# A change to a kernel

A Trainium2 kernel in raw Bass. Each change is traced through the code before it is run; then its result is given, and at the end why.

## The inputs

From the reference program:

~~~python
kernel_name = 'mk_cond_seq_d2_seqx_r4_4821d2'
~~~

The reference program's inputs, by name, type and shape:

~~~text
x: float32 [8, 512, 256]
cond_256: float32 [8, 64]
L0_cond_norm_w: float32 [256, 64]
L0_cond_up_w: float32 [2048, 256]
L0_cond_down_w: float32 [256, 1024]
L1_cond_attn_gamma_w: float32 [256, 64]
L1_cond_attn_beta_w: float32 [256, 64]
L1_cond_W_q: float32 [256, 256]
L1_cond_W_k: float32 [256, 256]
L1_cond_W_v: float32 [256, 256]
L1_cond_W_o: float32 [256, 256]
L1_cond_attn_alpha_w: float32 [256, 64]
L1_cond_ffn_gamma_w: float32 [256, 64]
L1_cond_ffn_beta_w: float32 [256, 64]
L1_cond_gate_w: float32 [1024, 256]
L1_cond_hidden_w: float32 [1024, 256]
L1_cond_out_w: float32 [256, 1024]
L1_cond_out_b: float32 [256]
L1_cond_ffn_alpha_w: float32 [256, 64]
~~~

## The kernel

This version passes the check below. Parts that the changes do not touch are left out, as marked.

~~~python
import concourse.bass as bass
from concourse import mybir
from contextlib import ExitStack
def cond_seq_kernel(nc, x_tok, xT, condT, vec_wT, up_wT, down_wT, wqT, wkT, wvT, woT, gate_wT, hidden_wT,
                    out_wT, out_b, out):
    f32 = mybir.dt.float32
    f32r = mybir.dt.float32r
    bf16 = mybir.dt.bfloat16
    ALU = mybir.AluOpType
    ACT = mybir.ActivationFunctionType
    AX = mybir.AxisListType
    P = 128
    B = condT.shape[1]
    C = condT.shape[0]
    D = vec_wT.shape[2]
    KD = D // P
    S = xT.shape[0] * P // B
    T = S // P
    FF = down_wT.shape[0]
    KF = FF // P
    NH = gate_wT.shape[1] // P
    HD = 16
    G = 4
    J = 4
    GP = G // 2
# ... lines 26 to 30 left out
    ROWS = 3 * HD
    SROWS = ROWS + 2
    ctx = ExitStack()
    with ctx:
        def sb(stack, name, shape, dt=f32, side="left"):
            return stack.enter_context(nc.sbuf_tensor(name, shape, dt, side=side))
        def sem(name):
            return ctx.enter_context(nc.semaphore(name))
# ... lines 39 to 43 left out
        single = [ctx.enter_context(nc.psum_tensor(f"bank{i}", [P, W], f32)) for i in range(6)]
        raw_pair = ctx.enter_context(nc.psum_tensor("raw_pair", [P, 2, W], f32))
        psum = [s[:] for s in single] + [raw_pair[:, half, :] for half in range(2)]
# ... lines 47 to 51 left out
        gate_w = [sb(ctx, f"gate_w{i}", [P, KD, NH * P], f32r) for i in range(2)]
        hidden_w = [sb(ctx, f"hidden_w{i}", [P, KD, NH * P], f32r) for i in range(2)]
        out_w = [sb(ctx, f"out_w{i}", [P, NH, D], f32r) for i in range(2)]
# ... lines 55 to 57 left out
        wo = [sb(ctx, f"wo{i}", [P, GP, D], f32r) for i in range(2)]
        x_in = sb(ctx, "x_in", [P, T, KD, P])
        xa_part = [sb(ctx, f"xa_part{i}", [P, KD, S], f32r) for i in range(2)]
# ... lines 61 to 69 left out
        o_st = sb(staged, "o_st", [P, GP, D], side="right")
        staged.close()
        q_stack = sb(ctx, "q_stack", [P, 2 * G, S], f32r, side="right")
        k_stack = sb(ctx, "k_stack", [P, 2 * G, S], f32r, side="right")
        split = sb(ctx, "split", [P, 8, S], f32r, side="right")
# ... lines 75 to 82 left out
        out_st = up_st[:, 1, :].rearrange("p (k n) -> p k n", k=NH)
# ... lines 84 to 101 left out
        alpha_stored = sem("alpha_stored")
        down_steps = sem("down_steps")
        mean_summed = sem("mean_summed")
        late = [(q_st, wq, wqT), (k_st, wk, wkT), (v_st, wv, wvT), (o_st, wo, woT),
# ... lines 106 to 117 left out
        up_val_done = sem("up_val_done")
        gelu_done = sem("gelu_done")
        h_done = sem("h_done")
# ... lines 121 to 126 left out
        x1_done = sem("x1_done")
# ... lines 128 to 135 left out
        CREDIT1 = {x_split: 1, x_scaled: 2, gelu_done: 2, h_done: 2, quantised: 1, down_done: 2, x1_done: 4, ms_done: 1, rstd_done: 2, ms2_done: 1,
# ... lines 137 to 140 left out
        ones_ready = sem("ones_ready")
# ... lines 142 to 148 left out
        pair_free = [sem("bank_a_free"), sem("bank_b_free")]
# ... lines 150 to 163 left out
        score_full = sem("score_full")
        exp_done = sem("exp_done")
# ... lines 166 to 191 left out
        CREDIT2 = {pair_free[0]: 1, pair_free[1]: 1, raw_read: 1, exp_done: 1, pv_done: 2, o_read: 1, on_low: 1,
                   shift_loaded: 1, prod_low: 1, q_in_low: 1, f_in_low: 2,
                   x2_done[0]: 1, x2_done[1]: 1, y_done: 2, y_stored[0]: 1, y_stored[1]: 1}
        def credited(s, value):
            return value + CREDIT1.get(s, CREDIT2.get(s, 0))
# ... lines 197 to 221 left out
        gate_bank = psum[0:2]
        val_bank = psum[2:4]
        down_bank = psum[5]
        xn_bank = psum[4]
        UP, TURN, DOWN, NORM, STORE = 1, 3, 3, 4, 5
        STEPS = B * T + STORE
        def load_tile(sp, n):
# ... lines 229 to 237 left out
            if live(n, 0):
                if n > T:
                    sp.wait_ge(x1_done, credited(x1_done, n - T))
                sp.dma_start(xt[:, n % (T + 1), :], x_tok[n // T, n % T * P:(n % T + 1) * P, :]) \
                    .then_inc(xt_loaded[n % (T + 1)], 16)
        def act_tile(act, n):
            def act_gelu(j):
# ... lines 245 to 247 left out
                act.wait_ge(h_done, credited(h_done, 2 * m + j - 1))
                nc.scalar.activation(gelu[:, j, :], gate_bank[j][:], ACT.Gelu, scale=rstd[:, m % 2:m % 2 + 1]) \
                    .then_inc(gelu_done, 1)
            if live(n, NORM):
                m = n - NORM
                act.wait_ge(x1_done, credited(x1_done, m + 1))
# ... lines 254 to 290 left out
        def pool_tile(pool, n):
            if live(n, 0):
                if n >= 2:
                    pool.wait_ge(up_val_done, 2 * n - 2)
# ... lines 295 to 297 left out
                pool.wait_ge(gelu_done, credited(gelu_done, 2 * n - 2))
                pool.wait_ge(h_done, credited(h_done, 2 * n - 2))
# ... lines 300 to 308 left out
        def pe_tile(pe, n):
# ... lines 310 to 320 left out
            def up_gate(j):
                up(j, 0, gate_bank, FF, gelu_done, up_gate_done)
            def up_value(j):
                up(j, 1, val_bank, 0, h_done, up_val_done)
# ... lines 325 to 330 left out
            if live(n, DOWN):
# ... lines 332 to 335 left out
                pe.wait_ge(x1_done, credited(x1_done, m))
# ... lines 337 to 350 left out
        def dve_tile(dve, n):
            if live(n, 0):
                dve.wait_ge(x_scaled, credited(x_scaled, n + 1))
                if n >= 2:
                    dve.wait_ge(up_val_done, 2 * n - 2)
# ... lines 356 to 359 left out
            def gate(j):
                m = n - UP
                dve.wait_ge(up_val_done, 2 * m + j + 1)
                dve.wait_ge(gelu_done, credited(gelu_done, 2 * m + j + 1))
                nc.vector.scalar_tensor_tensor(h[:, j * W:(j + 1) * W], val_bank[j][:],
                                               rstd[:, m % 2:m % 2 + 1], gelu[:, j, :], ALU.mult, ALU.mult) \
                    .then_inc(h_done, 1)
# ... lines 367 to 373 left out
            if live(n, DOWN):
# ... lines 375 to 381 left out
                nc.vector.scalar_tensor_tensor(x1t[:, m % T, :], down_bank[:, 0:D], dequant[:, m % 2:m % 2 + 1],
                                               xt[:, m % (T + 1), :], ALU.mult, ALU.add).then_inc(x1_done, 1)
# ... lines 384 to 388 left out
            if live(n, UP):
                m = n - UP
                gate(1)
                dve.wait_ge(h_done, credited(h_done, 2 * m + 2))
# ... lines 393 to 422 left out
        def store_alphas_sp(sp):
            sp.wait_ge(alpha_done, 3)
            sp.dma_start(alpha_dram, alpha_sb[:].rearrange("b a n -> b (a n)")).then_inc(alpha_stored, 16)
        def load_late_sp(sp, numbers):
            for n in numbers:
# ... lines 428 to 431 left out
                wo_rows = woT.rearrange("(g e j d) n -> e j d g n", g=GP, e=2, j=J)
                for j in range(J):
                    for e in range(2):
                        row = 32 * j + HD * e
                        sp.dma_start(o_st[row:row + HD, :, :], wo_rows[e, j]).then_inc(weight_loaded[n], 16)
# ... lines 437 to 485 left out
        def vector_pe(v, k):
            return nc.tensor.matmul(psum[7][:, (v * KD + k) * B:(v * KD + k + 1) * B],
# ... lines 488 to 493 left out
        def vectors_pe(pe):
# ... lines 495 to 500 left out
            for v in range(2):
                last = nc.tensor.matmul(psum[6][0:B, v * D:(v + 1) * D], cond_sb[:], vec_w[:, 5 + v, :],
                                        start=True, stop=True)
            last.then_inc(vectors_done, 1)
        def mean_pe(pe):
            pe.wait_ge(consts_ready, 4)
            pe.wait_ge(down_steps, 1)
            nc.tensor.matmul(psum[5][:, 0:1], ones[:], absum[:], start=True, stop=True).then_inc(mean_summed, 1)
        def vectors_view():
            return psum[7][:, 0:5 * KD * B].rearrange("p (v b) -> p b v", b=B)
# ... lines 511 to 518 left out
        def alphas_dve(dve):
            dve.wait_ge(vectors_done, 3)
            dve.wait_ge(small_loaded, 16 * 2)
            nc.vector.tensor_copy(alpha_sb[:, 0:2, :], psum[6][0:B, :].rearrange("b (a n) -> b a n", a=2)) \
# ... lines 523 to 535 left out
        def down_mean_dve(dve):
            dve.wait_ge(mean_summed, 1)
            nc.vector.tensor_scalar(mean[:], psum[5][:, 0:1], 1.0 / (FF * D), 1e-5, ALU.mult, ALU.max) \
# ... lines 539 to 552 left out
        def phase1_program(eng, tile_step, before):
            for n in range(STEPS):
                before(eng, n)
                tile_step(eng, n)
        PIECES = [(n, part) for n in range(7) for part in range((1, 1, 1, 1, 4, 4, 4)[n])]
        def pieces_at(n):
            return [i for i in range(len(PIECES)) if n == (3 + i if i < 2 else 5 + (i - 2) // 2)]
# ... lines 560 to 566 stand in the diff
        def before_sp(sp, n):
            if n == 1:
                load_up_sp(sp)
            elif n == 2:
                load_down_sp(sp)
                load_late_sp(sp, (0, 1, 2, 3))
            elif n == 3:
                sp.wait_ge(up_low, len(CHUNKS))
                load_late_sp(sp, (4, 5))
            elif n == T + 2:
                sp.wait_ge(down_steps, 6)
                load_late_sp(sp, (6,))
            elif n == 2 * T:
                store_alphas_sp(sp)
            elif n == XA_AT:
                for s in range(2):
                    sp.wait_ge(xa_stored[s], credited(xa_stored[s], 2 * 16))
                load_xa_sp(sp, 0)
            elif n == XA_NEXT_AT:
                for s in range(2):
# ... lines 587 to 592 stand in the diff
                    sp.wait_ge(pair_free[w], credited(pair_free[w], 1))
                    stack_dma(sp, 0, w, half, r)
        def before_act(act, n):
            if n == 0:
                load_small_act(act)
            elif n == 1:
                for i in range(len(CHUNKS)):
                    up_high_act(act, i)
            for i in pieces_at(n):
                late_high_act(act, i)
            if n == SPLIT_AT:
                split_xa_act(act, 0)
            for w in range(2):
                if n == QK_AT[w] + 1:
# ... lines 607 to 614 stand in the diff
        def before_pool(pool, n):
            if n == 0:
                constants_pool(pool)
            for i in pieces_at(n - 1):
                late_low_pool(pool, i)
# ... lines 620 to 625 stand in the diff
        def before_pe(pe, n):
            if n == 0:
                scale_pe(pe)
            elif n == 4:
                vectors_pe(pe)
            for w in range(2):
                if n == QK_AT[w]:
                    pe.wait_ge(par_ready, 2)
                    pe.wait_ge(alpha_done, 3)
                    qk_pe(pe, 0, 0, w, 0, psum[6 + w])
                if n == HALF_AT:
# ... lines 637 to 652 stand in the diff
            elif n == 1:
                for i in range(len(CHUNKS)):
                    up_low_dve(dve, i)
            elif n == STORE:
                vectors_dve(dve)
                alphas_dve(dve)
            for w in range(2):
# ... lines 660 to 675 stand in the diff
        x1_in = sb(ctx, "x1_in", [P, T, D])
        xf_part = [sb(ctx, f"xf_part{i}", [P, KD, S], f32r) for i in range(2)]
        x2 = sb(ctx, "x2", [P, T, D])
        o_sb = sb(ctx, "o_sb", [P, S])
        o_tok = sb(ctx, "o_tok", [P, S])
        o_pair = sb(ctx, "o_pair", [P, S])
        inv_sum = sb(ctx, "inv_sum", [P, S // 32, 1])
# ... lines 683 to 687 left out
        score_bank = psum[0:3]
        ab = psum[3:5]
        o_bank = psum[5]
        SOFTMAX_SCALE = HD ** -0.5
# ... lines 692 to 694 left out
        HALVES = 2 * G * T
        SHIFTS = 8 * 16
        STACK = 12 * 16
        RESERVED = NH - 2
        def staging(m, w, early=False):
            if m == 0 or early:
                return split[:, 2 + w, :], split[:, 6 + w, :]
            return hid[0][:, RESERVED + w, :], hid[1][:, RESERVED + w, :]
        PROJECTION = [(a, m, k) for k in range(KD) for a, m in PARTS]
        def qk_pe(pe, c, m, w, use, bank=None):
            bank = ab[w] if bank is None else bank
            pe.wait_ge(q_in_low, credited(q_in_low, c + 1))
            pe.wait_ge(pair_free[w], credited(pair_free[w], use))
# ... lines 708 to 712 left out
        def qk_act(act, m, w, use, bank=None, early=False):
# ... lines 714 to 717 left out
        def qk_dve(dve, m, w, n, bank=None, early=False):
# ... lines 719 to 721 left out
            nc.vector.scalar_tensor_tensor(low, bank[:], SOFTMAX_SCALE if w == 0 else 1.0, high.bitcast(f32),
                                           ALU.mult, ALU.subtract).then_inc(pair_free[w], 1)
        def stack_dma(eng, m, w, half, r, early=False):
            part = ((0, 0, 1), (0, 1, 0))[w][r]
            eng.dma_start((q_stack, k_stack)[w][64 * half + r:64 * half + ROWS:ROWS // HD, G * m:G * m + G, :]
                          .bitcast(f32), staging(m, w, early)[part][64 * half:64 * half + 64, :].bitcast(f32)) \
                .then_inc(stacked[m], 16)
        def stack_sp(sp, m, uses, scores=None, all_rows=False, early=False):
            for w in range(2):
                sp.wait_ge(pair_free[w], credited(pair_free[w], uses[w] + 1))
                if scores is not None:
                    sp.wait_ge(score_full, scores)
                for r in range(ROWS // HD - (2 if w == 1 and not all_rows else 0)):
                    for half in range(2):
                        stack_dma(sp, m, w, half, r, early)
        def stack_act(act, m, half, use, scores=None):
            act.wait_ge(pair_free[1], credited(pair_free[1], use + 1))
            if scores is not None:
                act.wait_ge(score_full, scores)
            for r in range(ROWS // HD - 2, ROWS // HD):
                stack_dma(act, m, 1, half, r)
        def v_pe(pe, c, m, use):
            pe.wait_ge(q_in_low, credited(q_in_low, c + 1))
            pe.wait_ge(pair_free[m], credited(pair_free[m], use))
# ... lines 746 to 751 left out
        def v_act(act, c, m, use):
            act.wait_ge(pv_done, credited(pv_done, c * 16))
            act.wait_ge(pair_full[m], use + 1)
            nc.scalar.activation(v_ext[:, m * HALF:(m + 1) * HALF, :, 0:HD],
                                 ab[m][:].rearrange("p (t h d) -> p t h d", t=HALF, d=HD), ACT.Copy) \
                .then_inc(pair_free[m], 1)
# ... lines 758 to 801 left out
        def shift_dma(eng, g, part, i):
# ... lines 803 to 805 left out
            eng.dma_start(dst[:, :, :, i, :].bitcast(f32), shift_rows[first:first + J * T, :]) \
                .then_inc(shift_loaded, 16)
        def shift_sp(sp, b, g, blocks=P // 32):
            sp.wait_ge(shift_turned, b * G + (g + 1))
            for part in range(2):
                for i in range(blocks):
                    shift_dma(sp, g, part, i)
# ... lines 813 to 832 left out
        def values_pe(pe, b, g, kt, v_use=None):
            if v_use is not None:
                m = kt // HALF
                pe.wait_ge(pair_free[m], credited(pair_free[m], v_use[m] + 1))
# ... lines 837 to 839 left out
            for j in range(J):
                last = nc.tensor.matmul(o_bank[32 * j:32 * j + HD + 1, :], v_ext[:, kt, J * g + j, :],
# ... lines 842 to 847 left out
        def sums_dve(dve, b, g):
# ... lines 849 to 851 left out
            nc.vector.transpose(o_tok[:], o_bank[:]).then_inc(o_read, 1)
        def divide_dve(dve, b, g):
            blocks = o_tok[:].rearrange("p (q d) -> p q d", d=32)
            dve.wait_ge(o_read, credited(o_read, b * G + (g + 1)))
            nc.vector.reciprocal(inv_sum[:], blocks[:, :, HD:HD + 1]).then_inc(norm_steps, 1)
            dve.wait_ge(norm_steps, b * (2 * G) + (2 * g + 1))
            pairs = o_pair[:].rearrange("p (q e d) -> p q e d", e=2, d=HD)
            nc.vector.tensor_tensor(pairs[:, :, g % 2, :], blocks[:, :, 0:HD],
                                    inv_sum[:].broadcast_to([P, S // 32, HD]), ALU.mult).then_inc(norm_steps, 1)
        def turn_dve(dve, b, gp):
            dve.wait_ge(norm_steps, b * (2 * G) + (4 * gp + 4))
            dve.wait_ge(on_low, credited(on_low, b * GP + gp))
            nc.vector.transpose(o_sb[:], o_pair[:]).then_inc(on_done, 1)
        def normalise_act(act, b, gp, wo_use=None):
            act.wait_ge(on_done, b * GP + (gp + 1))
            if wo_use is not None:
                act.wait_ge(pair_free[1], credited(pair_free[1], wo_use + 1))
            nc.scalar.activation(split[:, gp, :], o_sb[:], ACT.Copy).then_inc(on_high, 1)
        def normalise_pool(pool, b, gp):
            pool.wait_ge(on_high, b * GP + (gp + 1))
# ... lines 872 to 879 left out
        def wo_pe(pe, c, t, use):
            m = t // HALF
            if t == 0:
                pe.wait_ge(on_low, credited(on_low, c * GP + GP))
            if t % HALF == 0:
                pe.wait_ge(pair_free[m], credited(pair_free[m], use))
            steps = [(a, wp, gp) for gp in range(GP) for a, wp in PARTS]
            for i, (a, wp, gp) in enumerate(steps):
                last = nc.tensor.matmul(ab[m][:, (t % HALF) * D:(t % HALF + 1) * D],
                                        split[:, 4 * a + gp, t * P:(t + 1) * P], wo[wp][:, gp, :],
# ... lines 890 to 892 left out
        def wo_dve(dve, c, m, use):
# ... lines 894 to 896 left out
            nc.vector.tensor_tensor(by_tiles(scratch[m]), bank_view(m),
                                    aalpha[:].unsqueeze(1).broadcast_to([P, HALF, D]), ALU.mult) \
                .then_inc(pair_free[m], 1)
        def x2_dve(dve, c, m, use, rows=None):
# ... lines 901 to 903 left out
            dve.wait_ge(pair_free[m], credited(pair_free[m], use + 1))
# ... lines 905 to 919 left out
        def scaled_wo_pool(pool, step):
            halves_of = [x_in[:, 2 * n:2 * n + 2, :, :].rearrange("p t k n -> p t (k n)") for n in range(2)]
            scale = aalpha[:].unsqueeze(1).broadcast_to([P, GP, D])
            if step < 2:
                pool.wait_ge(aalpha_loaded, B * 16)
                nc.gpsimd.tensor_tensor(halves_of[step], wo[step][:].bitcast(f32), scale, ALU.mult) \
                    .then_inc(alpha_product, 1)
            elif step == 2:
                pool.wait_ge(alpha_product, 2)
                nc.gpsimd.tensor_tensor(halves_of[0], halves_of[0], halves_of[1], ALU.add).then_inc(alpha_product, 1)
            else:
                pool.wait_ge(scaled_high, 1)
                nc.gpsimd.tensor_tensor(wo[1][:], halves_of[0], wo[0][:].bitcast(f32), ALU.subtract) \
                    .then_inc(scaled_low, 1)
        def scaled_wo_act(act):
            act.wait_ge(alpha_product, 3)
            nc.scalar.activation(wo[0][:], x_in[:, 0:2, :, :].rearrange("p t k n -> p t (k n)"), ACT.Copy) \
# ... lines 937 to 958 left out
        def xf_pe(pe, c, use, normed=None):
            pe.wait_ge(xn3_done, 2 * c + 2)
            for k in range(KD):
                pe.wait_ge(pair_free[k], credited(pair_free[k], use[k]))
# ... lines 963 to 968 left out
        def xf_dve(dve, c, use, splits):
# ... lines 970 to 972 left out
            nc.vector.tensor_scalar(x_in[:, :, 0, :], ab[0][:].rearrange("p (t n) -> p t n", t=T),
                                    affine[:, 0:1], affine[:, KD:KD + 1], ALU.mult, ALU.add).then_inc(pair_free[0], 1)
        def xf_act(act, c, use, splits):
# ... lines 976 to 982 left out
            nc.scalar.activation(x_in[:, :, 1, :], ab[1][:].rearrange("p (t n) -> p t n", t=T), ACT.Identity,
                                 bias=affine[:, KD + 1:KD + 2], scale=affine[:, 1:2]).then_inc(pair_free[1], 1)
        def xf_pool(pool, c, use, order):
            for k in order:
                pool.wait_ge(pair_free[k], credited(pair_free[k], use[k] + 1))
# ... lines 988 to 990 left out
        def work_bank(n, f, spare):
            return psum[n] if spare and f % 2 == 1 else ab[n]
        def hidden_pe(pe, c, n, f, use, spare=False):
            order = (0, 1) if spare else (1, 0)
            pe.wait_ge(f_in_high, KD * (c + 1))
            pe.wait_ge(pair_free[n], credited(pair_free[n], use + (max(f - 1, 0) if spare else f)))
# ... lines 997 to 1003 left out
        def gate_act(act, c, f, use, spare=False):
            act.wait_ge(pair_full[0], use + (f + 1))
            if f > 0:
                act.wait_ge(pair_free[1], credited(pair_free[1], use + f))
            nc.scalar.activation(scratch[0][:], work_bank(0, f, spare)[:], ACT.Tanh, scale=0.5).then_inc(tanh_done, 1)
        def gate_dve(dve, c, f, spare=False):
            dve.wait_ge(tanh_done, c * NH + (f + 1))
            nc.vector.scalar_tensor_tensor(scratch[0][:], scratch[0][:], 1.0, work_bank(0, f, spare)[:], ALU.add, ALU.mult) \
                .then_inc(pair_free[0], 1)
        def product_dve(dve, c, f, use, spare=False):
            dve.wait_ge(pair_free[0], credited(pair_free[0], use + (f + 1)))
            dve.wait_ge(prod_low, credited(prod_low, c * NH + f))
            dve.wait_ge(pair_full[1], use + (f + 1))
            nc.vector.scalar_tensor_tensor(scratch[1][:], scratch[0][:], 0.5, work_bank(1, f, spare)[:], ALU.mult, ALU.mult) \
                .then_inc(pair_free[1], 1)
        def product_act(act, c, f, use, staged):
            if f == RESERVED:
                act.wait_ge(stacked[1], staged * STACK)
            act.wait_ge(pair_free[1], credited(pair_free[1], use + (f + 1)))
            nc.scalar.activation(hid[0][:, f, :], scratch[1][:], ACT.Copy).then_inc(prod_high, 1)
        def product_pool(pool, c, f):
            pool.wait_ge(prod_high, c * NH + (f + 1))
            nc.gpsimd.tensor_tensor(hid[1][:, f, :], scratch[1][:], hid[0][:, f, :].bitcast(f32), ALU.subtract) \
                .then_inc(prod_low, 1)
        def out_pe(pe, c, t, half, use):
            m = t // HALF
            if half == 0 and t % HALF == 0:
                pe.wait_ge(pair_free[m], credited(pair_free[m], use))
            pe.wait_ge(prod_low, credited(prod_low, c * NH + NH // 2 * (half + 1)))
            steps = [(a, wp, f) for f in range(NH) for a, wp in PARTS]
            n = len(steps) // 2
            for i in range(half * n, half * n + n):
                a, wp, f = steps[i]
                last = nc.tensor.matmul(ab[m][:, (t % HALF) * D:(t % HALF + 1) * D], hid[a][:, f, t * P:(t + 1) * P],
# ... lines 1038 to 1040 left out
        def out_dve(dve, c, m, use):
            dve.wait_ge(fscale_loaded, (c + 1) * 16)
            dve.wait_ge(prod_low, credited(prod_low, c * NH + NH))
            dve.wait_ge(pair_full[m], use + 1)
            nc.vector.tensor_tensor(by_tiles(scratch[m]), bank_view(m),
                                    fscale[:].unsqueeze(1).broadcast_to([P, HALF, D]), ALU.mult).then_inc(pair_free[m], 1)
        def out_pool(pool, c, m, use):
            pool.wait_ge(x2_biased, c + 1)
            pool.wait_ge(pair_free[m], credited(pair_free[m], use + 1))
# ... lines 1050 to 1055 stand in the diff
            return {"xf": 6, "ffn": 8, "out": 24} if following else {"xf": 7, "ffn": 9, "out": 25}
        def plan(ffn, following):
            table = [[] for _ in range(HALVES)]
            if ffn:
# ... lines 1060 to 1070 stand in the diff
                at_h = stages(following)
                table[at_h["xf"]] = [("xf",)]
                for f in range(NH):
                    table[at_h["ffn"] + 2 * f] = [("gate", f)]
                    table[at_h["ffn"] + 2 * f + 1] = [("hidden", f)]
                for n, pieces in enumerate(OUT_PIECES if following else OUT_PIECES[:LAST_PIECES]):
                    table[at_h["out"] + n] = [("out", t, half) for t, half in pieces]
            return table
        def uses(ffn, following):
            order = ["qk1"] * ffn + ["v"] + ["wo"] * ffn + ["qk0"] * (following > 0) + ["xf"] * ffn
            at = {stage: (n, n) for n, stage in enumerate(order)}
            n = len(order)
            at["hidden"] = n
            at["out"] = n + NH
            return at, (n + NH + 1 if ffn else n)
# ... lines 1086 to 1093 stand in the diff
            for i in range(FILL):
                nc.tensor.matmul(ab[1][:], wo[0][:, i % GP, 0:P], wo[1][:, 0:2, :].rearrange("p g n -> p (g n)"),
                                 start=(i == 0), stop=(i == FILL - 1))
        def fill_last_pe(pe, h, u, at):
            if h == LAST_FILLS[0]:
                pe.wait_ge(pair_free[0], credited(pair_free[0], u + at["wo"][0] + 1))
            for i in range(LAST_FILL):
                nc.tensor.matmul(ab[0][:], wo[0][:, i % GP, 0:P], wo[1][:, 0:2, :].rearrange("p g n -> p (g n)"),
                                 start=(i == 0), stop=(i == LAST_FILL - 1))
        def fill_pe(pe, h, u, at, count):
            if h == FILL_FIRST:
                pe.wait_ge(pair_free[0], credited(pair_free[0], u + at["v"][0] + 1))
            if h == FILL_NEXT:
                pe.wait_ge(pair_free[0], credited(pair_free[0], u + at["qk0"][0] + 1))
            for i in range(count):
                nc.tensor.matmul(ab[0][:], wo[0][:, i % GP, 0:P], wo[1][:, 0:2, :].rearrange("p g n -> p (g n)"),
                                 start=(i == 0), stop=(i == count - 1))
        BEFORE = 2
# ... lines 1112 to 1114 left out
        def excursion_pe(pe, b, h, ffn, following):
            g, kt = h // 2 // T, h // 2 % T
            rb, rg, e = raw_at(b, h + AHEAD)
            raws = following or h + AHEAD < RAWS * G
            for x in range(2):
                score_pe(pe, b, g, kt, 2 * (h % 2) + x)
                if raws and ffn:
# ... lines 1122 to 1138 stand in the diff
                if not following and h in LAST_FILLS:
                    fill_last_pe(pe, h, u, at)
                for p in table[h]:
                    if p[0] == "qk":
                        qk_pe(pe, b if p[1] == 1 else b + 1, p[1], p[2], u + at[f"qk{p[1]}"][p[2]])
                    elif p[0] == "v":
                        v_pe(pe, b, p[1], u + at["v"][p[1]])
                    elif p[0] == "wo":
                        wo_pe(pe, b - 1, p[1], u + at["wo"][p[1] // HALF])
                    elif p[0] == "xf":
                        xf_pe(pe, b - 1, both(u, at["xf"]))
                    elif p[0] == "out":
# ... lines 1151 to 1159 stand in the diff
                    if p[0] == "gate":
                        gate_act(act, b - 1, p[1], u + at["hidden"])
                    elif p[0] == "qk" and p[1:] != (1, 0):
                        if not ffn and p[2] == 0:
                            act.wait_ge(stacked[1], STACK)
                        qk_act(act, p[1], p[2], u + at[f"qk{p[1]}"][p[2]])
                for x in range(2):
                    exp_act(act, b, g, kt, 2 * (h % 2) + x)
                for p in done:
                    if p[0] == "hidden":
                        product_act(act, b - 1, p[1], u + at["hidden"], b + 1)
                        if not following and p[1] == 3:
                            scaled_wo_act(act)
                if ffn and h == 0:
# ... lines 1174 to 1182 stand in the diff
                for m in range(2):
                    if ffn and h == WO_AT + 1 + m:
                        squares_act(act, b - 1, m)
                if ffn and h == WO_AT + 3:
                    normed_act(act, b - 1)
                if ffn and h == at_h["xf"]:
                    xf_act(act, b - 1, both(u, at["xf"]), b + 2 if following else b + 1)
                if not ffn and h % RAWS == RAWS - 3:
# ... lines 1191 to 1199 stand in the diff
                    if p in (("qk", 1, 1), ("qk", 0, 1)):
                        qk_dve(dve, p[1], 1, 4 * b + (2 if p[1] == 1 else 4))
                    elif p[0] == "wo" and p[1] % HALF == HALF - 1:
                        wo_dve(dve, b - 1, p[1] // HALF, u + at["wo"][p[1] // HALF])
                        if p[1] == T - 1:
                            x2_dve(dve, b - 1, 1, u + at["wo"][1])
                    elif p[0] == "hidden":
                        product_dve(dve, b - 1, p[1], u + at["hidden"])
                    elif p[0] == "out" and p[1] % HALF == HALF - 1 and p[2] == 1:
# ... lines 1209 to 1212 left out
                if h < HALVES and (following or h + AHEAD < RAWS * G):
# ... lines 1214 to 1220 left out
                if ffn and h == WO_AT + 1:
                    x2_dve(dve, b - 1, 0, u + at["wo"][0])
                if ffn and h == WO_AT + 3:
                    normed_dve(dve, b - 1)
                if ffn and h == at_h["xf"] + 1:
                    xf_dve(dve, b - 1, both(u, at["xf"]), b + 2 if following else b + 1)
                for p in done:
                    if p[0] == "gate":
                        gate_dve(dve, b - 1, p[1])
                    elif p == ("qk", 0, 0):
                        qk_dve(dve, 0, 0, 4 * b + 4)
                if h < HALVES and h % 8 == 0 and (g > 0 or ffn):
                    sums_dve(dve, *last_of(b, g))
                if h == 0 and ffn:
                    divide_dve(dve, *last_of(b, g))
                if ffn and h == 0:
                    qk_dve(dve, 1, 0, 4 * b + 2)
                if h == 0 and ffn:
                    turn_dve(dve, b - 1, GP - 1)
                if h % 8 == 1 and g > 0:
# ... lines 1241 to 1247 stand in the diff
                done = table[h - 1] if h > 0 else []
                if ffn and h == 1:
# ... lines 1250 to 1256 stand in the diff
                if ffn and h == at_h["xf"]:
                    xf_pool(pool, b - 1, both(u, at["xf"]), (1, 0))
                    bias_pool(pool, b - 1)
                for p in done:
                    if p[0] == "hidden":
                        product_pool(pool, b - 1, p[1])
                        if not following and p[1] < 4:
                            scaled_wo_pool(pool, p[1])
                    elif p[0] == "out" and p[1] % HALF == HALF - 1 and p[2] == 1:
                        out_pool(pool, b - 1, p[1] // HALF, u + at["out"])
# ... lines 1267 to 1270 left out
            sp.dma_start(fbias[:], alpha_dram[c, 2 * D:3 * D].partition_broadcast(P)).then_inc(fbias_loaded, 16)
        def sp_fscale(sp, c):
            sp.wait_ge(y_done, credited(y_done, 2 * c))
            sp.dma_start(fscale[:], alpha_dram[c, D:2 * D].partition_broadcast(P)).then_inc(fscale_loaded, 16)
        def sp_store(sp, c):
            for m in range(2):
# ... lines 1277 to 1283 stand in the diff
            blocks = P // 32 if ffn else P // 64
            shift_sp(sp, b, 1, blocks)
            if ffn:
                sp.wait_ge(f_in_low, credited(f_in_low, b * KD))
            sp_x1(sp, b)
            if following > 1:
                sp.wait_ge(q_in_low, credited(q_in_low, b + 2))
                load_xa_sp(sp, b + 2)
            if ffn:
                sp.wait_ge(x2_biased, b)
            sp_fbias(sp, b)
            shift_sp(sp, b, 2, blocks)
            if following:
                stack_sp(sp, 0, both(u, at["qk0"]), b * 64 + 32)
            if ffn:
                sp_fscale(sp, b - 1)
            shift_sp(sp, b, 3, blocks)
            if following:
                shift_sp(sp, b + 1, 0, blocks)
            if ffn:
                sp_store(sp, b - 1)
        END = BEFORE + USES_FIRST + (B - 2) * USES_LOOP + uses(True, 0)[1]
        LAST_OUT = BEFORE + USES_FIRST + (B - 2) * USES_LOOP + uses(True, 0)[0]["out"]
# ... lines 1307 to 1314 stand in the diff
            for t in range(T):
                sp.wait_ge(x1_stored[t], credited(x1_stored[t], B * 16))
        def sp_after(sp):
            sp_fscale(sp, B - 1)
            for t in range(T):
# ... lines 1320 to 1326 left out
        def act_after(act):
            normalise_act(act, B - 1, GP - 1)
            for m in range(2):
                squares_act(act, B - 1, m, x1_in, (o_tok, o_pair)[m])
            normed_act(act, B - 1, x1_in, last_normed_rows)
            xf_act(act, B - 1, (END, END), B)
            for f in range(NH):
                gate_act(act, B - 1, f, END + 1, True)
# ... lines 1335 to 1342 stand in the diff
            xf_pool(pool, B - 1, (END, END), (1,))
            bias_pool(pool, B - 1, x1_in)
            for f in range(NH):
# ... lines 1346 to 1355 stand in the diff
                a, wp = part
                last = nc.tensor.matmul(LAST_WO_BANKS[t][:, 0:D], split[:, 4 * a + gp, t * P:(t + 1) * P], wo[wp][:, gp, :],
                                        start=(gp == 0 and part == PARTS[0]), stop=(gp == GP - 1 and part == PARTS[-1]))
                if gp == GP - 1 and part == PARTS[-1]:
                    last.then_inc(last_wo_full, 1)
# ... lines 1361 to 1367 left out
        def fill_last(pe, count):
            for i in range(count):
                nc.tensor.matmul(psum[2][:], wo[0][:, i % GP, 0:P], wo[1][:].rearrange("p g n -> p (g n)"),
                                 start=(i == 0), stop=(i == count - 1))
        def last_out_pe(pe, t, half):
            pe.wait_ge(prod_low, credited(prod_low, (B - 1) * NH + NH // 2 * (half + 1)))
            steps = [(a, wp, f) for f in range(NH) for a, wp in PARTS]
            n = len(steps) // 2
            for i in range(half * n, half * n + n):
                a, wp, f = steps[i]
                last = nc.tensor.matmul(LAST_BANKS[t][:, 0:D], hid[a][:, f, t * P:(t + 1) * P], out_w[wp][:, f, :],
# ... lines 1379 to 1381 left out
        def first_hidden_pe(pe, c, use):
            pe.wait_ge(f_in_high, KD * (c + 1))
            for n in range(2):
                pe.wait_ge(pair_free[n], credited(pair_free[n], use))
# ... lines 1386 to 1395 left out
        def pe_after(pe):
            pe.wait_ge(raw_read, credited(raw_read, B * RAWS * G))
            pe.wait_ge(pair_free[0], credited(pair_free[0], END))
            pe.wait_ge(exp_done, credited(exp_done, B * 64 - 2))
            pe.wait_ge(scaled_low, 1)
            pe.wait_ge(on_low, credited(on_low, (B - 1) * GP + 1))
# ... lines 1402 to 1407 left out
            pe.wait_ge(on_high, B * GP)
            for part in PARTS[:2]:
                last_wo_pe(pe, GP - 1, part)
            pe.wait_ge(on_low, credited(on_low, B * GP))
            last_wo_pe(pe, GP - 1, PARTS[2])
# ... lines 1413 to 1418 left out
            for f in range(1, NH):
                for n in range(2):
                    hidden_pe(pe, B - 1, n, f, END + 1, True)
            for half in range(2):
                for t in range(T):
# ... lines 1424 to 1431 stand in the diff
            scaled = (o_tok, o_pair)[t % 2][:, 0:D]
            nc.vector.tensor_tensor(scaled, LAST_BANKS[t][:, 0:D], fscale[:], ALU.mult).then_inc(out_scaled, 1)
            dve.wait_ge(x2_biased, B)
            dve.wait_ge(out_scaled, t + 1)
            nc.vector.tensor_tensor(x1_in[:, t, :], x1_in[:, t, :], scaled, ALU.add).then_inc(out_added, 1)
        def last_split_dve(dve):
            dve.wait_ge(on_high, B * GP)
            nc.vector.tensor_tensor(split[:, 4 + GP - 1, :], o_sb[:], split[:, GP - 1, :].bitcast(f32), ALU.subtract) \
                .then_inc(on_low, 1)
        def last_xf_dve(dve):
            dve.wait_ge(pair_free[0], credited(pair_free[0], END + 1))
# ... lines 1443 to 1445 left out
        def dve_after(dve):
# ... lines 1447 to 1455 left out
            last_xf_dve(dve)
            for f in range(NH):
                gate_dve(dve, B - 1, f, True)
                product_dve(dve, B - 1, f, END + 1, True)
            for t in range(T):
# ... lines 1461 to 1467 stand in the diff
                batch(eng, B - 2 + n, BEFORE + USES_FIRST + (B - 3 + n) * USES_LOOP, True, 1 - n)
            after(eng)
        with nc.Block() as block:
            @block.sync
            def _(sp):
                phase2_program(sp, sp_before, sp_batch, sp_after)
            @block.scalar
            def _(act):
                phase2_program(act, act_before, act_batch, act_after)
            @block.gpsimd
            def _(pool):
                phase2_program(pool, pool_before, pool_batch, pool_after)
            @block.tensor
            def _(pe):
                phase2_program(pe, pe_before, pe_batch, pe_after)
            @block.vector
            def _(dve):
                phase2_program(dve, dve_before, dve_batch, dve_after)
# ... lines 1486 to 1516 left out
~~~

## The check

Each version is built for the chip and then run in the instruction-level simulator with its race detector on. The run must end, and the outputs must be finite and agree with the reference within bounds. A version can fail by a data race, a semaphore race, a deadlock, NaN or inf, wrong values, a read of memory that it has not written, or a refusal by the build. The simulator fills memory that was never written with NaN and refuses most reads of bytes that still belong to an earlier tile.

## Change 1, to the kernel above

~~~diff
--- before.py
+++ after.py
@@ -560,7 +560,7 @@
         XA_AT, SPLIT_AT, ONES_AT, QK_AT, STACK_AT = 11, 13, (15, 16), (16, 17), 19
         RAWS_AT, XA_NEXT_AT = 23, 17
         HALF_AT, HALF_BANK = B * T + DOWN - 1, (psum[3], psum[2])
-        DRAIN_FILL = 6
+        EARLY, SHIFT_AT = 3, B * T
         def raws_before(n):
             return (n - RAWS_AT,) if 0 <= n - RAWS_AT < AHEAD else ()
         STACK_SP = [(0, half, r) for half in range(2) for r in range(ROWS // HD)] + [(1, half, 0) for half in range(2)]
@@ -587,6 +587,9 @@
                     sp.wait_ge(xa_stored[s], credited(xa_stored[s], 4 * 16))
                 sp.wait_ge(q_in_low, credited(q_in_low, 1))
                 load_xa_sp(sp, 1)
+            elif n == SHIFT_AT:
+                sp.wait_ge(alpha_stored, 16)
+                shift_sp(sp, 0, 0)
             elif 0 <= n - STACK_AT < 4:
                 sp.wait_ge(stack_ones, 2)
                 for w, half, r in STACK_SP[2 * (n - STACK_AT):2 * (n - STACK_AT) + 2]:
@@ -607,8 +610,12 @@
                     act.wait_ge(alpha_stored, 16)
                     qk_act(act, 0, w, 0, psum[6 + w])
                 if n == HALF_AT + w:
+                    if w == 0:
+                        act_batch(act, 0, BEFORE, False, 2, (0,))
                     act.wait_ge(stacked[0], STACK)
                     qk_act(act, 1, w, 1, HALF_BANK[w], True)
+            if HALF_AT < n < HALF_AT + EARLY:
+                act_batch(act, 0, BEFORE, False, 2, (n - HALF_AT,))
             if n in (STACK_AT, STACK_AT + 1):
                 act.wait_ge(stack_ones, 2)
                 stack_act(act, 0, n - STACK_AT, 0)
@@ -620,6 +627,9 @@
             for k in range(KD):
                 if n == SPLIT_AT + 1 + k:
                     split_first_pool(pool, k)
+            if n == HALF_AT:
+                pool.wait_ge(up_val_done, 2 * B * T)
+                nc.gpsimd.memset(v_ext[:, :, :, HD:HD + 1], 1.0).then_inc(ones_ready, 1)
             for half in range(2):
                 if n == ONES_AT[half]:
                     nc.gpsimd.memset(k_stack[:, G * half:G * (half + 1), :].bitcast(f32), 1.0).then_inc(stack_ones, 1)
@@ -637,16 +647,15 @@
                     if w == 0:
                         pe.wait_ge(gelu_done, credited(gelu_done, 2 * B * T))
                         pe.wait_ge(h_done, credited(h_done, 2 * B * T))
+                        pe_batch(pe, 0, BEFORE, False, 2, (0,))
                     qk_pe(pe, 0, 1, w, 1, HALF_BANK[w])
-            if n > HALF_AT:
-                drain_fill_pe(pe)
+            if HALF_AT < n < HALF_AT + EARLY:
+                if n == HALF_AT + 1:
+                    pe.wait_ge(pair_free[1], credited(pair_free[1], 2))
+                pe_batch(pe, 0, BEFORE, False, 2, (n - HALF_AT,))
             for e in raws_before(n):
                 for half in (1, 0):
                     raw_pe(pe, *raw_at(0, e), half)
-        def drain_fill_pe(pe):
-            for i in range(DRAIN_FILL):
-                nc.tensor.matmul(psum[0][:], wo[0][:, i % GP, 0:P], wo[1][:, 0:2, :].rearrange("p g n -> p (g n)"),
-                                 start=(i == 0), stop=(i == DRAIN_FILL - 1))
         def before_dve(dve, n):
             if n == 0:
                 scale_dve(dve)
@@ -660,16 +669,22 @@
                 if n == QK_AT[w] + 1:
                     qk_dve(dve, 0, w, 0, psum[6 + w])
                 if n == HALF_AT + w:
+                    if w == 0:
+                        dve_batch(dve, 0, BEFORE, False, 2, (0,))
                     qk_dve(dve, 1, w, 2, HALF_BANK[w], True)
+            if HALF_AT < n < HALF_AT + EARLY:
+                if n == HALF_AT + 1:
+                    nc.vector.memset(o_bank[:], 0.0)
+                dve_batch(dve, 0, BEFORE, False, 2, (n - HALF_AT,))
             for e in raws_before(n):
                 b, g, r = raw_at(0, e)
                 maximum_dve(dve, b, g, r)
                 if r == RAWS - 1:
                     shift_dve(dve, b, g)
         phase1.close()
-        hid = [sb(ctx, f"hid{i}", [P, NH, S], f32r) for i in range(2)]
         v_ext = sb(ctx, "v_ext", [P, T, G * J, HD + 1])
         probs = sb(ctx, "probs", [P, 2 * J, S])
+        hid = [sb(ctx, f"hid{i}", [P, NH, S], f32r) for i in range(2)]
         aalpha = sb(ctx, "aalpha", [P, D])
         fscale = sb(ctx, "fscale", [P, D])
         fbias = sb(ctx, "fbias", [P, D])
@@ -1050,6 +1065,7 @@
             nc.gpsimd.tensor_tensor(halves(x2, m), halves(x2, m), by_tiles(scratch[m]), ALU.add).then_inc(y_done, 1)
         WO_AT = 2
         QK0_AT, TO_STACK = (4, 5), 16
+        V_FIRST, QK0_FIRST = (1, 3), (7, 9)
         OUT_PIECES = ([(0, 0)], [(2, 0)], [(0, 1)], [(1, 0)], [(1, 1)], [(2, 1)], [(3, 0)], [(3, 1)])
         LAST_PIECES = 5
         def stages(following):
@@ -1060,11 +1076,11 @@
                 table[0] = [("qk", 1, 0), ("qk", 1, 1)]
                 table[1] = [("v", 0), ("v", 1)]
             else:
-                table[0] = [("v", 0)]
-                table[1] = [("v", 1)]
+                for m in range(2):
+                    table[V_FIRST[m]] = [("v", m)]
             if following:
                 for w in range(2):
-                    table[QK0_AT[w]] = [("qk", 0, w)]
+                    table[(QK0_AT if ffn else QK0_FIRST)[w]] = [("qk", 0, w)]
             if ffn:
                 table[WO_AT] = [("wo", 0), ("wo", 1)]
                 table[WO_AT + 1] = [("wo", 2), ("wo", 3)]
@@ -1086,8 +1102,8 @@
         def both(u, stage):
             return tuple(u + n for n in stage)
         FILL = 3
-        LONG_FILLS = {6: 2, 20: 7}
-        FILL_FIRST, FILL_NEXT = 3, QK0_AT[1] + 1
+        LONG_FILLS = {20: 7}
+        FILL_FIRST, FILL_NEXT = V_FIRST[1] + 2, QK0_FIRST[1] + 2
         LAST_FILLS, LAST_FILL = (4, 5, 6), 2
         def fill_behind_pe(pe, u, at):
             pe.wait_ge(pair_free[1], credited(pair_free[1], u + at["xf"][1] + 1))
@@ -1122,17 +1138,22 @@
                     raw_pe(pe, rb, rg, e, 1 - x)
                 elif raws:
                     raw_half_pe(pe, rb, rg, e, 1 - x, h)
-        def pe_batch(pe, b, u, ffn, following):
+        def pe_batch(pe, b, u, ffn, following, hs=None):
             table, at = plan(ffn, following), uses(ffn, following)[0]
-            for h in range(HALVES):
+            for h in hs or range(HALVES):
+                if h == HALVES:
+                    break
                 excursion_pe(pe, b, h, ffn, following)
-                if not ffn and h == 1:
+                if not ffn and h == 2:
+                    pe.wait_ge(x1_done, credited(x1_done, B * T))
+                    pe.wait_ge(ones_ready, 1)
+                if not ffn and h == V_FIRST[1]:
                     pe.wait_ge(xa_done, credited(xa_done, B * T))
                 n = h // 2
                 if h % 2 == 0 and (n > 0 or ffn):
                     pb, pg = last_of(b, n // T) if n % T == 0 else (b, n // T)
                     values_pe(pe, pb, pg, (n - 1) % T, both(u, at["v"]) if n in (1, 1 + HALF) else None)
-                if not ffn and not table[h] and (h % 2 == 1 or h in LONG_FILLS):
+                if not ffn and h >= EARLY and not table[h] and (h % 2 == 1 or h in LONG_FILLS):
                     fill_pe(pe, h, u, at, LONG_FILLS.get(h, FILL))
                 if ffn and following and h == stages(following)["xf"] + 1:
                     fill_behind_pe(pe, u, at)
@@ -1151,9 +1172,11 @@
                         out_pe(pe, b - 1, p[1], p[2], u + at["out"])
                     else:
                         hidden_pe(pe, b - 1, 0 if p[0] == "gate" else 1, p[1], u + at["hidden"])
-        def act_batch(act, b, u, ffn, following):
+        def act_batch(act, b, u, ffn, following, hs=None):
             table, at, at_h = plan(ffn, following), uses(ffn, following)[0], stages(following)
-            for h in range(HALVES):
+            for h in hs or range(HALVES):
+                if h == HALVES:
+                    break
                 g, kt = h // 2 // T, h // 2 % T
                 done = table[h - 1] if h > 0 else []
                 for p in done:
@@ -1174,9 +1197,10 @@
                     qk_act(act, 1, 0, u + at["qk1"][0])
                 if ffn and h == 1:
                     normalise_act(act, b - 1, GP - 1)
-                if h in (1, 2):
-                    v_act(act, b, h - 1, u + at["v"][h - 1])
-                if following and h == 2:
+                for m in range(2):
+                    if h == (1 + m if ffn else V_FIRST[m] + 1):
+                        v_act(act, b, m, u + at["v"][m])
+                if following and h == (2 if ffn else V_FIRST[1] + 1):
                     split_xa_act(act, b + 1)
                 if g == 2 and h % 8 == 2:
                     normalise_act(act, b, 0, u + at["wo"][1] if ffn else None)
@@ -1191,9 +1215,9 @@
                     shift_act(act, *raw_at(b, h - 1 + AHEAD)[:2])
                 if following and h in (TO_STACK, TO_STACK + 1):
                     stack_act(act, 0, h - TO_STACK, u + at["qk0"][1], b * 64 + 32)
-        def dve_batch(dve, b, u, ffn, following):
+        def dve_batch(dve, b, u, ffn, following, hs=None):
             table, at, at_h = plan(ffn, following), uses(ffn, following)[0], stages(following)
-            for h in range(HALVES + 1):
+            for h in hs or range(HALVES + 1):
                 g = h // 2 // T
                 done = table[h - 1] if h > 0 else []
                 for p in done:
@@ -1241,7 +1265,7 @@
                     divide_dve(dve, b, g - 1)
                 if h % 8 == 2 and g == 2:
                     turn_dve(dve, b, 0)
-        def pool_batch(pool, b, u, ffn, following):
+        def pool_batch(pool, b, u, ffn, following, hs=None):
             table, at, at_h = plan(ffn, following), uses(ffn, following)[0], stages(following)
             for h in range(HALVES + 1):
                 g = h // 2 // T
@@ -1250,7 +1274,7 @@
                     normalise_pool(pool, b - 1, GP - 1)
                 if g == 2 and h % 8 == 2:
                     normalise_pool(pool, b, 0)
-                if following and h == 2:
+                if following and h == (2 if ffn else V_FIRST[1] + 1):
                     split_xa_pool(pool, b + 1)
                 if ffn and h == WO_AT + 3:
                     rstd_pool(pool, b - 1)
@@ -1277,7 +1301,7 @@
                 sp.wait_ge(y_done, credited(y_done, 2 * c + (m + 1)))
                 sp.dma_start(out[c, m * HALF * P:(m + 1) * HALF * P, :].rearrange("(t p) n -> p t n", p=P),
                              halves(x2, m)).then_inc(y_stored[m], 16)
-        def sp_batch(sp, b, u, ffn, following):
+        def sp_batch(sp, b, u, ffn, following, hs=None):
             at = uses(ffn, following)[0]
             if ffn:
                 stack_sp(sp, 1, both(u, at["qk1"]), all_rows=True)
@@ -1307,8 +1331,6 @@
         LAST_BANKS = (psum[2], psum[5], psum[6], psum[7])
         def sp_before(sp):
             phase1_program(sp, load_tile, before_sp)
-            sp.wait_ge(alpha_stored, 16)
-            shift_sp(sp, 0, 0)
             stack_sp(sp, 1, (1, 1), all_rows=True, early=True)
             for s in range(2):
                 sp.wait_ge(xa_stored[s], credited(xa_stored[s], B * T // 2 * 16))
@@ -1335,8 +1357,6 @@
                 product_act(act, B - 1, f, END + 1, B)
         def pool_before(pool):
             phase1_program(pool, pool_tile, before_pool)
-            pool.wait_ge(x1_done, credited(x1_done, B * T))
-            nc.gpsimd.memset(v_ext[:, :, :, HD:HD + 1], 1.0).then_inc(ones_ready, 1)
         def pool_after(pool):
             rstd_pool(pool, B - 1)
             out_pool(pool, B - 2, 1, LAST_OUT)
@@ -1346,10 +1366,6 @@
                 product_pool(pool, B - 1, f)
         def pe_before(pe):
             phase1_program(pe, pe_tile, before_pe)
-            pe.wait_ge(gelu_done, credited(gelu_done, 2 * B * T))
-            pe.wait_ge(h_done, credited(h_done, 2 * B * T))
-            pe.wait_ge(pair_free[1], credited(pair_free[1], 2))
-            pe.wait_ge(x1_done, credited(x1_done, B * T))
         LAST_WO_BANKS = (psum[6], psum[7], psum[3], psum[1])
         def last_wo_pe(pe, gp, part):
             for t in range(T):
@@ -1424,8 +1440,6 @@
                     last_out_pe(pe, t, half)
         def dve_before(dve):
             phase1_program(dve, dve_tile, before_dve)
-            nc.vector.memset(o_bank[:], 0.0)
-            dve.wait_ge(ones_ready, 1)
         def last_out_dve(dve, t):
             dve.wait_ge(fscale_loaded, B * 16)
             dve.wait_ge(out_full, t + 1)
@@ -1461,7 +1475,7 @@
                 last_out_dve(dve, t)
         def phase2_program(eng, before, batch, after):
             before(eng)
-            batch(eng, 0, BEFORE, False, 2)
+            batch(eng, 0, BEFORE, False, 2, range(EARLY, HALVES + 1))
             with eng.Fori(0, B - 3) as i:
                 batch(eng, i + 1, i * USES_LOOP + (BEFORE + USES_FIRST), True, 2)
             for n in range(2):
~~~

### Trace

**Step 1. Hunks in order.**
- Constants: `DRAIN_FILL` goes; `EARLY, SHIFT_AT = 3, B * T`.
- `before_sp`: `shift_sp(sp, 0, 0)` moves to n = `SHIFT_AT` (shift rows, `shift_loaded`).
- `before_act`, `before_pe`, `before_dve`: trips h = 0, 1, 2 of batch 0 run at n = `HALF_AT`, +1, +2 (banks 0-3, 5-7, `probs`, `v_ext`).
- `before_pool`: the ones memset of `v_ext` moves to `HALF_AT`, behind `up_val_done`.
- The drain fills on `psum[0]` go. The `o_bank` memset moves to `HALF_AT + 1`.
- Allocation: `v_ext`, `probs` now precede `hid`.
- `plan`: v at h = 1, 3 and qk0 at 7, 9 in batch 0; fill constants follow.
- `pe/act/dve_batch` take `hs`; PE waits move to h == 2 and h == 3; `v_act` and `split_xa` move to match.
- `pe_before`, `pool_before` and `dve_before` lose their waits, `sp_before` its `alpha_stored` wait; `phase2_program` passes `range(EARLY, HALVES + 1)`.

**Step 2. Trip coverage.** `STEPS = B*T + 5` and `HALF_AT = B*T + 2`, so n = B\*T+2, +3, +4 are the last three steps, giving h = 0, 1, 2. The batch resumes at h = 3. PE and ACT break at `h == HALVES`; DVE still runs h = HALVES. `hs` = (0,) is a non-empty tuple, so `hs or range(...)` keeps it. Pool and SP ignore `hs`: they run their whole first batch once. Pool's printed actions at h < 3 need `ffn`, apart from the split, now at 4. No trip is doubled or lost.

**Step 3. Score banks against phase 1.** `score_bank = psum[0:3]` coincides with `gate_bank` and `val_bank[0]`. Could h = 0 overwrite a gate or value still being read? PE first waits for `gelu_done` and `h_done` at `2 * B * T`: every gelu has read its gate bank and every gate product its value bank. Closed for h = 0.

At n = HALF_AT+1, `qk_pe` for w = 1 writes `psum[2]`, which scores may use. `pe.wait_ge(pair_free[1], credited(pair_free[1], 2))` comes before h = 1, and `qk_dve` w = 1 gives that increment after its read of the bank. For h = 0 the rotation is in left-out lines. If x = 0, 1 take banks 0, 1, then `psum[2]` and `psum[3]` are untouched; in any case h = 0 precedes `qk_pe` w = 1 by a step.

**Step 4. Does that wait deadlock?** It needs DVE and ACT to reach n = HALF_AT+1. ACT at HALF_AT needs the scores of h = 0 and the qk bank, both issued by PE before its tile of that step. DVE needs the raw product of h = 0, also issued. Their tile steps at HALF_AT need at most PE's work in `pe_tile(HALF_AT)`, on DVE the down product for m = B\*T-1, and that tile precedes the wait. No edge points forward.

**Step 5. Shift at SP.** Scores of h = 0 need the shifts of (0, 0). `shift_sp` at n = B\*T issues 2 parts × 4 blocks = 8 DMAs, equal to `SHIFTS = 8 * 16`. It waits for `shift_turned` 1, produced in DVE's step with `r == RAWS - 1` of group 0. The numbers fit RAWS = 8: `RAWS * G` against HALVES = 32 with T = 4. Group 0 then ends at n = 23 + 7 = 30. With B = 8, SHIFT_AT is 32. B is `condT.shape[1]`, and `cond_256` is [8, 64], so B is 8. Can the blocked SP starve DVE's step 30? All token tiles (n < B\*T) were issued earlier, and `alpha_stored` was started at n = 2\*T. The elif values 11, 17, 19..22 do not equal 32. Closed under these sizes.

**Step 6. `v_ext` ones and placement.** `T * G*J * (HD+1) * 4` = 4 × 16 × 17 × 4 = 4352 bytes; `probs` is 8 × 512 × 4 = 16384. These 20736 bytes now start at the base of the memory released by `phase1.close()`. Does anything of phase 1 still live there? The memset waits only for `up_val_done >= 2 * B * T`. That frees buffers whose last reader is the up product. The exp writes to `probs` follow `score_full` from PE scores, which follow all ups and the gelu/h waits. The phase-1 allocation order is left out, so the tenant is not visible. If the up weights stand first, the wait is exact; no printed line contradicts this. The total size is unchanged, so `aalpha` onward keeps its place.

**Step 7. `hid` moved up.** Its first write is the qk1 staging of batch 1 or `product_act`, after all of phase 1 on ACT. PE has by then passed x1 and xa waits, and SP has passed `x1_stored`, `xa_stored` before stacking into later batches. Nothing early touches `hid`: early qk m = 1 uses `split` through `early=True`. Closes as far as printed.

**Step 8. `o_bank` is `down_bank`.** The last down read is in `dve_tile(HALF_AT)` for m = B\*T-1; the memset follows on the same DVE queue at HALF_AT+1. It has no increment. What orders it before `values_pe` at h = 2? DVE's next work is the maximum of trip h = 1, which frees the raw pair. PE's raw product in h = 2 reuses that pair before `values_pe`. The raw wait itself is left out; its count form shows in `credited(raw_read, B * RAWS * G)`, one per raw. ScalarE/VectorE/GpSimdE queues are strict FIFO, as the Trainium skill's "PSUM — Partial Sum Buffer" states. `x1_done` at h = 2 adds the down read. Issue order alone is not completion, but the later increment comes from an instruction on that FIFO writing after the memset. This is the thinnest chain, and no contradiction appears.

**Step 9. v products.** v0 at h = 1 writes `ab[0] = psum[3]`, with `use` = 2 + 0: it waits for `pair_free[0]` 2, that is, `qk_dve` m = 1, w = 0 has read `psum[3]`. v1 at h = 3 writes `psum[4] = xn_bank`; `xa_done >= B * T` is waited for at `h == V_FIRST[1]`. `v_act` runs at h = 2 and 4. `values_pe` at h = 2 (n = 1) needs `pair_free[0]` 3, given by ACT's h = 2 after its exps; those scores are issued by PE's excursion before `values_pe`. At h = 6 it needs `pair_free[1]` 3 from h = 4. `ones_ready` is waited for at h = 2 by PE, the reader. No cycle.

**Step 10. Split and qk0.** `split_xa_act` at h = 4 follows `v_act` m = 1, which waited for `pair_full[1]`, so both v products have read `xa_part`. Pool splits at 4. `qk_pe` c = 1 at h = 7 waits for `q_in_low`. `qk_act` at h = 8 waits for `stacked[1]` = STACK before overwriting `split` staging; 12 DMAs from `stack_sp(..., all_rows=True, early=True)` supply it.

**Step 11. Fills.** First fill h = 5: waits for v0's evacuation of `ab[0]`. h = 7 and 9 have table entries, so no fill comes between qk0 w = 0 and h = 11, where FILL_NEXT waits for its read. The removed key 6 leaves no unguarded fill.

**Step 12. Weighing.** No certain fault is found. The riskiest access is the early ones memset into reused phase-1 memory, closed by `pool.wait_ge(up_val_done, 2 * B * T)` provided up weights stand at the base. The unsignalled `o_bank` memset is second, closed through the raw reuse. Should it fail, a data race on one of these would be first. The forecast is a pass.

Verdict before the run: it passes the check (chance of passing: 80 in 100).

### Result

The version passed the check.

## Why change 1 passed

A near version failed with a data race:

~~~text
PsumBankConflict: PSUM bank conflict (core 0): Activation READ(bank1) and the earlier PE WRITE(bank1) both use PSUM bank 1, partitions 0-31, and nothing orders them: the earlier instruction is PE instruction #1417 and engine Activation is only synchronized with PE instructions through #1415.
Prior Instruction I-5280 :  PE Matmult wait:S[exp_done]>=R[PE_tmp_5260] out=[dt.float32@bank1_set:[[512, 128], [1, 512]]] in=[dt.float32r@q_stack_set+262144:[[4096, 50], [1, 512]], dt.float32r@k_stack_set+262144:[[4096, 50], [1, 128]]] start_tensor_calc=True stop_tensor_calc=True tile_size=(64, 128) tile_position=(64, 0)  update:S[score_full]++1
[cut]
~~~

From that version to this one:

~~~diff
--- before.py
+++ after.py
@@ -1176,4 +1176,6 @@
             table, at, at_h = plan(ffn, following), uses(ffn, following)[0], stages(following)
             for h in hs or range(HALVES):
+                if h == HALVES:
+                    break
                 g, kt = h // 2 // T, h // 2 % T
                 done = table[h - 1] if h > 0 else []
~~~

The easiest break was the trip count of batch 0. `phase2_program` now passes `range(EARLY, HALVES + 1)` to every engine, with the end that `dve_batch`'s own range has. In `act_batch` that trip must not run, and `if h == HALVES:` / `break` stops it. `pe_batch` has the same stop. The earlier kernel was protected by its own `for h in range(HALVES):`.

The near version lacks only that stop in `act_batch`. There Activation runs one more trip: g = 4, kt = 0, and two further `exp_act` calls with x = 0 and 1, while PE issues no matching scores for batch 0. Those extra calls would take `score_full` counts that batch 1's scores give, shifted against the banks: a wait met by one score, and a read of the bank that a later score writes, so Activation reads a score bank too soon.

The message fits: an Activation read of bank 1 is synchronized with PE only through #1415, and the score matmul that writes the bank is #1417. That matmul waits on `exp_done` against a register and increments `score_full`. Which Activation instruction reads is not printed, and the body of `exp_act` is left out, so the exact pair is likely, not proved.

The deciding rule is in the message and on the PSUM page: two engines may not use one bank in the same partitions unless something orders them.

The trace in hindsight. The forecast was right. Step 2 decided it: it names the break on PE and ACT and the extra DVE trip, which is exactly where the near version differs. Step 3 is false in one place: PE's line is `if n == HALF_AT:`, not `HALF_AT + w`, so `qk_pe` for w = 1 is issued at `HALF_AT`, in the same step as h = 0 and after it, and not a step later. Its wait on `pair_free[1]` still comes before h = 1. Steps 3, 4, 5, 6 and 8 rested in part on left-out lines: the score bank rotation, the raw waits, RAWS = 8, and the phase-1 tenants under `v_ext`. The pass settles for the simulator the two doubts of step 12, the early ones memset and the unsignalled `o_bank` memset; on a chip both are not run.

To carry over. When a loop range is passed in to several engines and made one trip longer for one of them, check that each other engine stops before that trip, since unmatched work shifts its semaphore counts against its partner's.
